# Semaphore ordering of the two one-hot index lookups inside the block-wise top-k of the PEER layer

A Trainium2 kernel in raw Bass, reviewed for correctness before it was run.

## The reference

~~~python
import numpy as np
import jax
import jax.numpy as jnp
def _softmax(x, axis=-1):
    return jax.nn.softmax(x, axis=axis)
def _gelu(x):
    return jax.nn.gelu(x, approximate=True)
def _silu(x):
    return jax.nn.silu(x)
def _sigmoid(x):
    return jax.nn.sigmoid(x)
def _layernorm(x, axis=-1, eps=1e-05):
    m = jnp.mean(x, axis=axis, keepdims=True)
    v = jnp.var(x, axis=axis, keepdims=True)
    return (x - m) / jnp.sqrt(v + eps)
def _scatter_add(tgt, idx, src, axis=0):
    return tgt.at[idx].add(src)
def _segment_sum(src, seg, n):
    return jax.ops.segment_sum(src, seg, n)
kernel_name = 'mk_adaln_ffn_d2_seqx_r4_a8d453'
def setup_inputs(seed: int=0):
    np.random.seed(seed)
    _w = jnp.asarray
    def _rec_inputs():
        import jax
        import jax.numpy as jnp
        _rk = jax.random.key(seed)
        x = -0.0002928 + 1 * jax.random.normal(jax.random.fold_in(_rk, 1), (16, 256, 256), jnp.float32)
        _lenS = 256 - jax.random.randint(jax.random.fold_in(_rk, 7), (16,), 0, max(1, 256 // 4) + 1, jnp.int32)
        _lenS2 = 256 - jax.random.randint(jax.random.fold_in(_rk, 8), (16,), 0, max(1, 256 // 4) + 1, jnp.int32)
        cond_1024 = 0.0061147 + 1.02565 * jax.random.normal(jax.random.fold_in(_rk, 11), (16, 256), jnp.float32)
        return (x, cond_1024)
    x, cond_1024 = _rec_inputs()
    def _L0_cond_setup():
        import jax, jax.numpy as jnp
        import numpy as np
        D, HS, HE, E, K = (256, 512, 256, 8, 2)
        B, T = (4, 256)
        N_SHARED = 1
        key = jax.random.key(seed)
        ks = jax.random.split(key, 9)
        g = lambda k, shape, s: jax.random.normal(k, shape, jnp.float32) * s
        return {'x': g(ks[0], (B, T, D), 1.0), 't_emb': g(ks[1], (B, D), 1.0), 'router_W': g(ks[2], (2 * D, E), 0.01), 'router_bias': jnp.zeros((E,), jnp.float32), 'w1': g(ks[3], (D, HS), 0.02), 'w3': g(ks[4], (D, HS), 0.02), 'w2': g(ks[5], (HS, D), 0.02), 'W1e': g(ks[6], (E, D, HE), 0.02), 'W2e': g(ks[7], (E, HE, D), 0.02)}
    _L0_cond_all = _L0_cond_setup()
    _L0_cond_in = {k: v for k, v in _L0_cond_all.items() if k in ('router_W', 'router_bias', 'w1', 'w3', 'w2', 'W1e', 'W2e')}
    del _L0_cond_all
    def _L0_ffn_setup():
        import jax, jax.numpy as jnp
        import numpy as np
        TOPK = 8
        BN_EPS = 1e-05
        key = jax.random.key(seed)
        ks = jax.random.split(key, 5)
        b, n, d = (2, 256, 256)
        h, nk, kd = (8, 64, 128)
        ne = nk * nk
        scale = 0.02
        return {'inputs': jax.random.normal(ks[0], (b, n, d), jnp.float32), 'gamma': jnp.ones((d,), jnp.float32), 'beta': jnp.zeros((d,), jnp.float32), 'w_q': jax.random.normal(ks[1], (2 * h * kd, d), jnp.float32) * scale, 'keys': jax.random.normal(ks[2], (h, nk, 2, kd), jnp.float32) * scale, 'key_in': jax.random.normal(ks[3], (ne, d), jnp.float32) * scale, 'key_out': jax.random.normal(ks[4], (ne, d), jnp.float32) * scale}
    _L0_ffn_all = _L0_ffn_setup()
    _L0_ffn_in = {k: v for k, v in _L0_ffn_all.items() if k in ('gamma', 'beta', 'w_q', 'keys', 'key_in', 'key_out')}
    del _L0_ffn_all
    def _L1_cond_setup():
        import jax, jax.numpy as jnp
        import numpy as np
        import math
        D = 256
        H = 256
        key = jax.random.key(seed)
        k1, k2, k3, k4 = jax.random.split(key, 4)
        x = jax.random.normal(k1, (64, 128, D), dtype=jnp.float32)
        h0 = jax.random.normal(k2, (64, H), dtype=jnp.float32)
        Wx = jax.random.normal(k3, (D, 4 * H), dtype=jnp.float32) / math.sqrt(D)
        Wh = jax.random.normal(k4, (H, 4 * H), dtype=jnp.float32) / math.sqrt(H)
        b = jnp.zeros((4 * H,), dtype=jnp.float32)
        return {'x': x, 'h0': h0, 'Wx': Wx, 'Wh': Wh, 'b': b}
    _L1_cond_all = _L1_cond_setup()
    _L1_cond_in = {k: v for k, v in _L1_cond_all.items() if k in ('Wx', 'Wh', 'b')}
    del _L1_cond_all
    def _L1_ffn_setup():
        import jax, jax.numpy as jnp
        import numpy as np
        D = 256
        H = 16
        DK = D // H
        E = 8
        DFF = 4 * D
        TOPK = 2
        EPS = 1e-05
        def _layernorm(x, g, b):
            m = jnp.mean(x, axis=-1, keepdims=True)
            v = jnp.mean(jnp.square(x - m), axis=-1, keepdims=True)
            return (x - m) * jax.lax.rsqrt(v + EPS) * g + b
        key = jax.random.key(seed)
        ks = jax.random.split(key, 16)
        s_in = 1.0 / np.sqrt(D)
        s_ff = 1.0 / np.sqrt(DFF)
        return {'x': jax.random.normal(ks[0], (2, 512, D), dtype=jnp.float32), 'ln1_g': jnp.ones((D,), jnp.float32), 'ln1_b': jnp.zeros((D,), jnp.float32), 'w_qkv': jax.random.normal(ks[1], (D, 3 * D), jnp.float32) * s_in, 'b_qkv': jnp.zeros((3 * D,), jnp.float32), 'w_o': jax.random.normal(ks[2], (D, D), jnp.float32) * s_in, 'b_o': jnp.zeros((D,), jnp.float32), 'ln2_g': jnp.ones((D,), jnp.float32), 'ln2_b': jnp.zeros((D,), jnp.float32), 'gate_w': jax.random.normal(ks[3], (D, E), jnp.float32) * s_in, 'gate_b': jnp.zeros((E,), jnp.float32), 'W1': jax.random.normal(ks[4], (E, D, DFF), jnp.float32) * s_in, 'b1': jnp.zeros((E, DFF), jnp.float32), 'W2': jax.random.normal(ks[5], (E, DFF, D), jnp.float32) * s_ff, 'b2': jnp.zeros((E, D), jnp.float32)}
    _L1_ffn_all = _L1_ffn_setup()
    _L1_ffn_in = {k: v for k, v in _L1_ffn_all.items() if k in ('ln1_g', 'ln1_b', 'w_qkv', 'b_qkv', 'w_o', 'b_o', 'ln2_g', 'ln2_b', 'gate_w', 'gate_b', 'W1', 'b1', 'W2', 'b2')}
    del _L1_ffn_all
    return {'x': x, 'cond_1024': cond_1024, 'L0_cond_router_W': _L0_cond_in['router_W'], 'L0_cond_router_bias': _L0_cond_in['router_bias'], 'L0_cond_w1': _L0_cond_in['w1'], 'L0_cond_w3': _L0_cond_in['w3'], 'L0_cond_w2': _L0_cond_in['w2'], 'L0_cond_W1e': _L0_cond_in['W1e'], 'L0_cond_W2e': _L0_cond_in['W2e'], 'L0_ffn_gamma': _L0_ffn_in['gamma'], 'L0_ffn_beta': _L0_ffn_in['beta'], 'L0_ffn_w_q': _L0_ffn_in['w_q'], 'L0_ffn_keys': _L0_ffn_in['keys'], 'L0_ffn_key_in': _L0_ffn_in['key_in'], 'L0_ffn_key_out': _L0_ffn_in['key_out'], 'L1_cond_Wx': _L1_cond_in['Wx'], 'L1_cond_Wh': _L1_cond_in['Wh'], 'L1_cond_b': _L1_cond_in['b'], 'L1_ffn_ln1_g': _L1_ffn_in['ln1_g'], 'L1_ffn_ln1_b': _L1_ffn_in['ln1_b'], 'L1_ffn_w_qkv': _L1_ffn_in['w_qkv'], 'L1_ffn_b_qkv': _L1_ffn_in['b_qkv'], 'L1_ffn_w_o': _L1_ffn_in['w_o'], 'L1_ffn_b_o': _L1_ffn_in['b_o'], 'L1_ffn_ln2_g': _L1_ffn_in['ln2_g'], 'L1_ffn_ln2_b': _L1_ffn_in['ln2_b'], 'L1_ffn_gate_w': _L1_ffn_in['gate_w'], 'L1_ffn_gate_b': _L1_ffn_in['gate_b'], 'L1_ffn_W1': _L1_ffn_in['W1'], 'L1_ffn_b1': _L1_ffn_in['b1'], 'L1_ffn_W2': _L1_ffn_in['W2'], 'L1_ffn_b2': _L1_ffn_in['b2']}
def reference(x, cond_1024, L0_cond_router_W, L0_cond_router_bias, L0_cond_w1, L0_cond_w3, L0_cond_w2, L0_cond_W1e, L0_cond_W2e, L0_ffn_gamma, L0_ffn_beta, L0_ffn_w_q, L0_ffn_keys, L0_ffn_key_in, L0_ffn_key_out, L1_cond_Wx, L1_cond_Wh, L1_cond_b, L1_ffn_ln1_g, L1_ffn_ln1_b, L1_ffn_w_qkv, L1_ffn_b_qkv, L1_ffn_w_o, L1_ffn_b_o, L1_ffn_ln2_g, L1_ffn_ln2_b, L1_ffn_gate_w, L1_ffn_gate_b, L1_ffn_W1, L1_ffn_b1, L1_ffn_W2, L1_ffn_b2):
    import jax
    import jax.numpy as jnp
    def _L0_cond_ref(x, t_emb, router_W, router_bias, w1, w3, w2, W1e, W2e):
        import jax, jax.numpy as jnp
        import numpy as np
        D, HS, HE, E, K = (256, 512, 256, 8, 2)
        B, T = (4, 256)
        N_SHARED = 1
        Bb, Tt, C = x.shape
        xf = x.reshape(-1, C)
        tf = jnp.broadcast_to(t_emb[:, None, :], (Bb, Tt, C)).reshape(-1, C)
        N = xf.shape[0]
        shared = jax.nn.silu(xf @ w1) * (xf @ w3) @ w2
        s = jax.nn.sigmoid((jnp.concatenate([xf, tf], axis=-1) @ router_W).astype(jnp.float32))
        sel_scores = s + router_bias
        _, topk_idx = jax.lax.top_k(sel_scores, K)
        s_sel = jnp.take_along_axis(s, topk_idx, axis=1)
        denom = s_sel.sum(axis=1, keepdims=True)
        gates = jnp.where(denom > 1e-09, s_sel / (denom + 1e-09), 1.0 / K).astype(x.dtype)
        combine = jnp.zeros((N, E), x.dtype).at[jnp.arange(N)[:, None], topk_idx].add(gates)
        h = jax.nn.gelu(jnp.einsum('nc,ech->enh', xf, W1e), approximate=False)
        y = jnp.einsum('enh,ehc->enc', h, W2e)
        routed = jnp.einsum('ne,enc->nc', combine, y)
        return ((shared + routed) / (N_SHARED + K)).reshape(Bb, Tt, C)
    def _L0_ffn_ref(inputs, gamma, beta, w_q, keys, key_in, key_out):
        import jax, jax.numpy as jnp
        import numpy as np
        TOPK = 8
        BN_EPS = 1e-05
        b, n, d = inputs.shape
        h, nk, _, kd = keys.shape
        k = TOPK
        x = inputs.reshape(b * n, d)
        mu = jnp.mean(x, axis=0)
        var = jnp.mean(jnp.square(x - mu), axis=0)
        xn = (x - mu) * jax.lax.rsqrt(var + BN_EPS) * gamma + beta
        q = (xn @ w_q.T).reshape(b, n, 2, h, kd).transpose(2, 0, 1, 3, 4)
        sim = jnp.einsum('pbnhd,hkpd->pbnhk', q, keys)
        s, i = jax.lax.top_k(sim, k)
        sx, sy = (s[0], s[1])
        ix, iy = (i[0], i[1])
        all_scores = (sx[..., :, None] + sy[..., None, :]).reshape(b, n, h, k * k)
        all_idx = (ix[..., :, None] * nk + iy[..., None, :]).reshape(b, n, h, k * k)
        scores, pk = jax.lax.top_k(all_scores, k)
        idx = jnp.take_along_axis(all_idx, pk, axis=-1)
        w_down = key_in[idx]
        w_up = key_out[idx]
        o = jnp.einsum('bnd,bnhkd->bnhk', inputs, w_down)
        o = jax.nn.gelu(o, approximate=False) * jax.nn.softmax(scores, axis=-1)
        return jnp.einsum('bnhk,bnhkd->bnd', o, w_up)
    def _L1_cond_ref(x, h0, Wx, Wh, b):
        import jax, jax.numpy as jnp
        import numpy as np
        import math
        D = 256
        H = 256
        Hdim = h0.shape[1]
        xW = jnp.einsum('ntd,dk->ntk', x, Wx) + b
        c0 = jnp.zeros_like(h0)
        def step(carry, xw_t):
            prev_h, prev_c = carry
            a = xw_t + prev_h @ Wh
            i = jax.nn.sigmoid(a[:, :Hdim])
            f = jax.nn.sigmoid(a[:, Hdim:2 * Hdim])
            o = jax.nn.sigmoid(a[:, 2 * Hdim:3 * Hdim])
            g = jnp.tanh(a[:, 3 * Hdim:])
            next_c = f * prev_c + i * g
            next_h = o * jnp.tanh(next_c)
            return ((next_h, next_c), next_h)
        xW_t = jnp.swapaxes(xW, 0, 1)
        _, hs = jax.lax.scan(step, (h0, c0), xW_t)
        hn = jnp.swapaxes(hs, 0, 1)
        return hn
    def _L1_ffn_ref(x, ln1_g, ln1_b, w_qkv, b_qkv, w_o, b_o, ln2_g, ln2_b, gate_w, gate_b, W1, b1, W2, b2):
        import jax, jax.numpy as jnp
        import numpy as np
        D = 256
        H = 16
        DK = D // H
        E = 8
        DFF = 4 * D
        TOPK = 2
        EPS = 1e-05
        def _layernorm(x, g, b):
            m = jnp.mean(x, axis=-1, keepdims=True)
            v = jnp.mean(jnp.square(x - m), axis=-1, keepdims=True)
            return (x - m) * jax.lax.rsqrt(v + EPS) * g + b
        B, S, _ = x.shape
        h = _layernorm(x, ln1_g, ln1_b)
        qkv = h @ w_qkv + b_qkv
        q, k, v = jnp.split(qkv, 3, axis=-1)
        q = q.reshape(B, S, H, DK)
        k = k.reshape(B, S, H, DK)
        v = v.reshape(B, S, H, DK)
        scores = jnp.einsum('bqhd,bkhd->bhqk', q, k) / np.sqrt(DK)
        attn = jax.nn.softmax(scores, axis=-1)
        o = jnp.einsum('bhqk,bkhd->bqhd', attn, v).reshape(B, S, D)
        x = x + o @ w_o + b_o
        h = _layernorm(x, ln2_g, ln2_b).reshape(B * S, D)
        logits = h @ gate_w + gate_b
        topv, topi = jax.lax.top_k(logits, TOPK)
        gw = jax.nn.softmax(topv, axis=-1)
        ew = jnp.sum(jax.nn.one_hot(topi, E, dtype=h.dtype) * gw[..., None], axis=1)
        hid = jax.nn.relu(jnp.einsum('td,edf->etf', h, W1) + b1[:, None, :])
        out_e = jnp.einsum('etf,efd->etd', hid, W2) + b2[:, None, :]
        moe = jnp.einsum('etd,te->td', out_e, ew)
        return x + moe.reshape(B, S, D)
    x = x + _L0_ffn_ref(_L0_cond_ref(x, cond_1024, L0_cond_router_W, L0_cond_router_bias, L0_cond_w1, L0_cond_w3, L0_cond_w2, L0_cond_W1e, L0_cond_W2e), L0_ffn_gamma, L0_ffn_beta, L0_ffn_w_q, L0_ffn_keys, L0_ffn_key_in, L0_ffn_key_out)
    x = x + _L1_ffn_ref(_L1_cond_ref(x, cond_1024, L1_cond_Wx, L1_cond_Wh, L1_cond_b), L1_ffn_ln1_g, L1_ffn_ln1_b, L1_ffn_w_qkv, L1_ffn_b_qkv, L1_ffn_w_o, L1_ffn_b_o, L1_ffn_ln2_g, L1_ffn_ln2_b, L1_ffn_gate_w, L1_ffn_gate_b, L1_ffn_W1, L1_ffn_b1, L1_ffn_W2, L1_ffn_b2)
    return x
_drawn_inputs = setup_inputs
def setup_inputs(seed=0):
    import zlib
    import numpy as np
    out = dict(_drawn_inputs(seed))
    spreads = {'L0_cond_router_bias': (0.0, 0.8),
     'L0_ffn_gamma': (1.0, 0.6),
     'L0_ffn_beta': (0.0, 0.8),
     'L1_cond_b': (0.0, 0.1),
     'L1_ffn_ln1_g': (1.0, 0.2),
     'L1_ffn_ln1_b': (0.0, 0.1),
     'L1_ffn_b_qkv': (0.0, 0.1),
     'L1_ffn_b_o': (0.0, 0.1),
     'L1_ffn_ln2_g': (1.0, 0.2),
     'L1_ffn_ln2_b': (0.0, 0.1),
     'L1_ffn_gate_b': (0.0, 0.1),
     'L1_ffn_b1': (0.0, 0.525),
     'L1_ffn_b2': (0.0, 0.369)}
    factors = {'L0_cond_router_W': 8.0,
     'L0_cond_w1': 8.0,
     'L0_cond_w3': 8.0,
     'L0_cond_w2': 8.0,
     'L0_cond_W1e': 8.0,
     'L0_cond_W2e': 8.0,
     'L0_ffn_w_q': 8.0,
     'L0_ffn_keys': 8.0,
     'L0_ffn_key_in': 8.0,
     'L0_ffn_key_out': 8.0}
    for name, (base, spread) in spreads.items():
        noise = np.random.default_rng([zlib.crc32(name.encode()), seed]).standard_normal(out[name].shape)
        drawn = base * np.exp(spread * noise) if base else spread * noise
        out[name] = jnp.asarray(drawn.astype(out[name].dtype))
    for name, factor in factors.items():
        out[name] = (out[name] * factor).astype(out[name].dtype)
    return out
~~~

## The kernel before

This version failed with a data race:

~~~text
RaceCondition: Single-core race (core 0)
WRITE(arena) without proper synchronization with prior op READ(arena) which is DVE instruction #523, but this WRITE is only synchronized with DVE instructions through #522.
Prior Instruction I-37282 : DVE TensorReduce wait:S[tk]>=11 out=[dt.float32@arena_set+38560:[[53200, 128], [1, 64]]] in=[dt.float32@arena_set+16544:[[53200, 128], [8, 64], [1, 8]]] op=AluOpType.add axis=AxisListType.X  update:S[tk]++1
Current Instruction I-37283 : DVE TensorTensor out=[dt.float32@arena_set+16544:[[53200, 128], [1, 512]]] in=[dt.float32@arena_set+38496:[[53200, 128], [1, 64], [0, 8]], dt.float32@arena_set+128:[[53200, 128], [0, 64], [1, 8]]] op=AluOpType.is_equal  update:S[tk]++1
~~~

Parts that the change does not touch are left out, as marked.

~~~python
import concourse.bass as bass
from concourse import mybir
from contextlib import ExitStack
NB, T, D = 16, 256, 256
N = NB * T
class Arena:
    def __init__(self, t, words):
        self.t, self.words, self.at = t, words, 0
    def take(self, *dims, dt=None):
        n = 1
        for d in dims:
            n *= d
        half = dt is not None and mybir.dt.size(dt) == 2
        w = (n + 1) // 2 if half else n
        w = (w + 7) // 8 * 8
        v = self.t[:, self.at:self.at + w]
        self.at += w
        assert self.at <= self.words, (self.at, self.words)
        if dt is not None:
            v = v.bitcast(dt)
        v = v[:, 0:n]
        if len(dims) == 2:
# ... lines 23 to 28 left out
class Sems(dict):
    def __init__(self, nc, ctx):
        self.nc, self.ctx = nc, ctx
    def __missing__(self, name):
        self[name] = self.ctx.enter_context(self.nc.semaphore(name))
        return self[name]
def build(nc, I, out):
    f32, f16, bf16, u32 = mybir.dt.float32, mybir.dt.float16, mybir.dt.bfloat16, mybir.dt.uint32
    ALU, ACT, AX = mybir.AluOpType, mybir.ActivationFunctionType, mybir.AxisListType
    WORDS = 53200
    ctx = ExitStack()
    with ctx:
        s = Sems(nc, ctx)
        arena = Arena(ctx.enter_context(nc.sbuf_tensor("arena", [128, WORDS], f32)), WORDS)
        ps = ctx.enter_context(nc.psum_tensor("ps", [128, 4096], f32))
        x1d = nc.dram_tensor("x1_scratch", [T, NB, D], f32, kind="Internal").ap()
        x2d = nc.dram_tensor("x2_scratch", [32, 128, D], f32, kind="Internal").ap()
        xsd = nc.dram_tensor("xs_scratch", [9216, D], f32, kind="Internal").ap()
        ysd = nc.dram_tensor("ys_scratch", [9216, D], f32, kind="Internal").ap()
# ... lines 48 to 61 left out
        NBK = 72
# ... lines 63 to 66 left out
        def assign_vector(e, d, k, o1, o2, oo, cum, tot, pre_, cnt8, cntu, nb8, end8, cmp_, sf, eidf):
            e.wait_ge(d, k)
            e.tensor_tensor(oo, o1, o2, ALU.add).then_inc(d, 1)
            e.wait_ge(s["as_cum"], 1 if k == 12 else 2)
            e.tensor_copy(cum, bank(6)[:, 0:256].rearrange("p (a b) -> p a b", b=8)).then_inc(d, 1)
            e.wait_ge(s["as_tot"], 1 if k == 12 else 2)
            e.tensor_copy(tot, bank(7)[:, 0:256].rearrange("p (a b) -> p a b", b=8)).then_inc(d, 1)
            e.wait_ge(d, k + 3)
# ... lines 75 to 139 left out
        NXA = 8
# ... lines 141 to 143 left out
        TL = take(8)
# ... lines 145 to 156 left out
        def shared_tensor(e, n):
            x_ = xT[:, :, 512 * n:512 * n + 512]
            e.wait_ge(s[f"x_in{n}"], 16)
            for c in range(4):
                u, i = 2 * (c % 2), 4 * n + c
                for w, b, freed in ((w1, u, "sh_si"), (w3, u + 1, "sh_hs")):
                    if i >= 2:
                        e.wait_ge(s[freed], i - 1)
                    if n == 5 and c < 2:
                        e.wait_ge(s["a_hb" if c == 0 else "a_hid"], NBK)
                    e.matmul(bank(b), w[:, 0, 128 * c:128 * c + 128], x_[:, 0, :], start=True, stop=False)
                    e.matmul(bank(b), w[:, 1, 128 * c:128 * c + 128], x_[:, 1, :], start=False, stop=True
# ... lines 169 to 426 left out
            e.dma_start(iota8, I["iota8"]).then_inc(s["rw"], 16)
            e.dma_start(cT, I["condT"]).then_inc(s["rw"], 16)
            e.dma_start(rW, I["rW"]).then_inc(s["rw"], 16)
            e.dma_start(rb, I["rb"]).then_inc(s["rw"], 16)
            for i in range(8):
                e.dma_start(xT[:, :, 512 * i:512 * i + 512], I["xT"][:, :, 512 * i:512 * i + 512]).then_inc(s[f"x_in{i}"], 16)
            e.wait_ge(s["x_in1"], 16)
            e.dma_start(w1, I["w1"]).then_inc(s["shw"], 16)
            e.dma_start(w3, I["w3"]).then_inc(s["shw"], 16)
            e.dma_start(w2, I["w2"]).then_inc(s["shw"], 16)
            e.dma_start(tri, I["tri"]).then_inc(s["tri"], 16)
            e.dma_start(i72, I["iota72"]).then_inc(s["tri"], 16)
            e.wait_ge(s["zt"], 1)
            e.wait_ge(s["x_in7"], 16)
            xsz = xsd.rearrange("(p n) d -> p (n d)", p=128)
            for i in range(8):
                e.dma_start(xsz[:, 2304 * i:2304 * i + 2304], zt).then_inc(s["zero"], 16)
            e.dma_start(xtok, I["xtb"].rearrange("m p d -> p m d")).then_inc(s["xtok"], 16)
            e.wait_ge(s["xtok"], 16)
            e.dma_start(W1e.rearrange("p e (a b) -> p e a b", a=2), I["W1e"]).then_inc(s["we"], 16)
            e.dma_start(W2e.rearrange("p e (a b) -> p e a b", a=2), I["W2e"]).then_inc(s["we"], 16)
            e.wait_ge(s["scatter"], 1024)
            e.wait_ge(s["zero"], 128)
            for n in range(7):
                expert_load_sync(e, n)
            for n in range(NBK + 1):
                if n:
                    expert_store_sync(e, n - 1)
                if n + 7 < NBK:
                    expert_load_sync(e, n + 7)
            e.wait_ge(s["sh_dn"], 16)
            e.dma_start(wq, I["wq"]).then_inc(s["wqk"], 16)
            e.dma_start(kT, I["keysT"]).then_inc(s["wqk"], 16)
            e.dma_start(Wh, I["Wh"]).then_inc(s["wx"], 16)
        wq, kT, Wh = take_at(after_a, 16, 256), take_at(after_a + 4096, 16, 64), take_at(after_a + 5120, 2, 1024)
        kin, kout = take_at(after_a + 8192, 32 * 2 * 128).rearrange("p (k j d) -> p k j d", k=2, j=32), \
            take_at(after_a + 16384, 32, 256)
        wr_ = take_at(after_a + 24576, 2, 1024)
        arena.at = WORDS - 7360
        ga, ba, mv = take(2), take(2), take(2, 2)
        a_, b_ = take(2), take(2)
        Kc, Wx = take(2, 1024), take(2, 1024)
        W3 = take(3, 2, 1024, dt=bf16)
        lb, h0 = take(8), take(2, 16)
        def prep_tensor(e):
            e.wait_ge(s["wqk"], 32)
            for c in range(2):
                for g in range(16):
                    b = 2 * c + g // 8
                    m = e.matmul(bank(b)[:, 64 * (g % 8):64 * (g % 8) + 64], wq[:, g, 128 * c:128 * c + 128], kT[:, g, :],
                                 start=True, stop=True)
                    if g % 8 == 7:
                        m.then_inc(s["kc_mm"], 1)
        def prep_scalar(e):
            e.wait_ge(s["ones"], 1)
            e.wait_ge(s["ab"], 1)
            e.activation(a_, mv[:, :, 1], ACT.Sqrt, bias=epst).then_inc(s["a_sq"], 1)
        def prep_vector(e):
            ab, w = s["ab"], s["w3"]
            e.tensor_copy(mv, mv0).then_inc(ab, 1)
            e.wait_ge(s["a_sq"], 1)
            e.reciprocal(a_, a_).then_inc(ab, 1)
            e.wait_ge(s["gb"], 32)
            e.wait_ge(ab, 2)
            e.tensor_tensor(a_, a_, ga, ALU.mult).then_inc(ab, 1)
            e.wait_ge(ab, 3)
            e.tensor_tensor(b_, mv[:, :, 0], a_, ALU.mult).then_inc(ab, 1)
            e.wait_ge(ab, 4)
            e.tensor_tensor(b_, ba, b_, ALU.subtract).then_inc(ab, 1)
            for i in range(4):
                e.wait_ge(s["kc_mm"], i + 1)
                e.tensor_copy(Kc[:, i // 2, 512 * (i % 2):512 * (i % 2) + 512], bank(i)).then_inc(s["kc"], 1)
            e.wait_ge(s["wx"], 64)
            e.tensor_scalar(Wx[:, :, 768:1024], Wx[:, :, 768:1024], 2.0, None, ALU.mult).then_inc(w, 1)
            e.tensor_scalar(lb[:, 6:8], lb[:, 6:8], 2.0, None, ALU.mult).then_inc(w, 1)
            e.tensor_scalar(Wh[:, :, 0:768], Wh[:, :, 0:768], 0.5, None, ALU.mult).then_inc(w, 1)
            e.wait_ge(w, 3)
            e.tensor_copy(W3[:, 0], Wh).then_inc(w, 1)
            e.wait_ge(w, 4)
            e.tensor_tensor(wr_, Wh, W3[:, 0], ALU.subtract).then_inc(w, 1)
            e.wait_ge(w, 5)
            e.tensor_copy(W3[:, 1], wr_).then_inc(w, 1)
            e.wait_ge(w, 6)
            e.tensor_tensor(W3[:, 2], wr_, W3[:, 1], ALU.subtract).then_inc(w, 1)
            e.tensor_scalar(h0, h0, 2.0, None, ALU.mult).then_inc(w, 1)
        def prep_sync(e):
            e.dma_start(ga, I["gamma"]).then_inc(s["gb"], 16)
            e.dma_start(ba, I["beta"]).then_inc(s["gb"], 16)
            e.dma_start(Wx, I["Wx"]).then_inc(s["wx"], 16)
            e.dma_start(lb, I["lb"]).then_inc(s["wx"], 16)
            e.dma_start(h0, I["h0T"]).then_inc(s["wx"], 16)
            e.dma_start(kin, I["kinT"]).then_inc(s["kin"], 16)
            e.dma_start(kout, I["kout"]).then_inc(s["kout"], 16)
        arena.at = after_a
        iot = take(32, 64, dt=f16)
        G = take(32, 128)
        Y12 = take(2, 32, 64, dt=f16)
        pr, eq = take(8, 8, 8), take(64, 8)
        assert arena.at == after_a + 8192
        arena.at = after_a + 24576
        X = take(128, 64, dt=f16)
        xn = take(2, 128)
        S8, I8, I8f = take(16, 8), take(16, 8, dt=u32), take(16, 8)
        sc, pk = take(8, 8), take(8, 8, dt=u32)
        ab, abf = take(2, 64, dt=u32), take(2, 64)
        ixy = take(2, 64)
        ge, es, ss = take(64), take(8, 8), take(8)
        Z = take(3, 2, 64)
        R3 = take(3, 64)
        xh16 = take(4, 64, dt=f16)
        xl16, wv = take(64, dt=f16), take(2, 64, dt=f16)
        xr = take(2, 256)
        x1 = take(2, 256)
        xW = take(2, 8, 8, 16)
        cst, gt, pre_g = take(2, 16), take(2, 8, 16), take(8, 16)
        m1, m2, th, hr = take(2, 16), take(2, 16), take(2, 16), take(2, 16)
        h3 = take(2, 2, 3, 16, dt=bf16)
        assert arena.at <= WORDS - 7360
        NBLK = 32
        prf = pr.rearrange("p a b c -> p a (b c)")
        io8_64 = iota8.unsqueeze(1).to_broadcast([128, 64, 8])
        eqh = eq.rearrange("p (h r) a -> p h r a", h=8)
        gate_ps = bank(6)[:, 0:384].rearrange("p (c s) -> p c s", c=8)
        STEP_AT = {"W1": 0, "W5": 1, "J0": 2, "J3": 3, "J6": 4, "J9": 5, "J12": 6, "J15": 7}
        def dup(v):
            return v.unsqueeze(1).to_broadcast([128, 2, 64])
        def step_at(blk, place):
            t = 8 * blk - 10 + STEP_AT[place] if blk and place in STEP_AT else -1
            return range(t, t + 1) if t >= 0 else ()
        def gdense_tensor(e, blk, jp):
            b, g = 2 + jp % 2, 16 * blk + jp
            if g >= 2:
                e.wait_ge(s["G"], g - 1)
            for i in range(2):
                for k in range(2):
                    m = e.matmul(bank(b)[:, 128 * i:128 * i + 128], kin[:, k, 2 * jp + i, :],
                                 xcT[:, k, 128 * blk:128 * blk + 128], start=(k == 0), stop=(k == 1))
            m.then_inc(s["gd"], 1)
        def gdense_scalar(e, blk, jp):
            e.wait_ge(s["gd"], 16 * blk + jp + 1)
            if blk:
                e.wait_ge(s["om"], 16 * (blk - 1) + jp + 1)
            e.activation(G[:, 2 * jp:2 * jp + 2, :], bank(2 + jp % 2)[:, 0:256].rearrange("p (a b) -> p a b", a=2),
                         ACT.Gelu).then_inc(s["G"], 1)
        def sim_norm_scalar(e, blk):
            if blk:
                e.wait_ge(s["sim"], 2 * blk)
            for c in range(2):
                a = e.activation(xn[:, c, :], xcT[:, c, 128 * blk:128 * blk + 128], ACT.Identity, bias=b_[:, c:c + 1],
                                 scale=a_[:, c:c + 1])
            a.then_inc(s["xn"], 1)
        def sim_tensor(e, blk, h):
            e.wait_ge(s["xn"], blk + 1)
            if blk:
                e.wait_ge(s["tk"], 22 * (blk - 1) + 2)
                if h == 0:
                    e.wait_ge(s["zv"], 6 * (blk - 1) + 2)
            e.matmul(bank(h), xn[:, 0, :], Kc[:, 0, 512 * h:512 * h + 512], start=True, stop=False)
            e.matmul(bank(h), xn[:, 1, :], Kc[:, 1, 512 * h:512 * h + 512], start=False, stop=True).then_inc(s["sim"], 1)
        def topk_vector(e, blk, piece):
            tk, k = s["tk"], 22 * blk
            if piece < 4:
                if piece == 0:
                    e.wait_ge(s["sim"], 2 * blk + 2)
                for g in range(4 * piece, 4 * piece + 4):
                    m = e.max(S8[:, g, :], ps[:, 64 * g:64 * g + 64])
                if piece == 3:
                    m.then_inc(tk, 1)
            elif piece < 8:
                if piece == 4:
                    e.wait_ge(tk, k + 1)
                for g in range(4 * piece - 16, 4 * piece - 12):
                    m = e.max_index(I8[:, g, :], S8[:, g, :], ps[:, 64 * g:64 * g + 64])
                if piece == 7:
                    m.then_inc(tk, 1)
            elif piece == 8:
                e.wait_ge(tk, k + 2)
                e.tensor_copy(I8f, I8).then_inc(tk, 1)
                e.tensor_tensor(pr, S8[:, 0:8, :].unsqueeze(3).to_broadcast([128, 8, 8, 8]),
                                S8[:, 8:16, :].unsqueeze(2).to_broadcast([128, 8, 8, 8]), ALU.add).then_inc(tk, 1)
            elif piece == 9:
                e.wait_ge(tk, k + 4)
                for h in range(8):
                    m = e.max(sc[:, h, :], prf[:, h, :])
                m.then_inc(tk, 1)
            elif piece == 10:
                e.wait_ge(tk, k + 5)
                for h in range(8):
                    m = e.max_index(pk[:, h, :], sc[:, h, :], prf[:, h, :])
                m.then_inc(tk, 1)
                e.tensor_tensor(es, sc, sc[:, :, 0:1].to_broadcast([128, 8, 8]), ALU.subtract).then_inc(tk, 1)
            elif piece < 13:
                q = piece - 11
                if q == 0:
                    e.wait_ge(tk, k + 6)
                    e.tensor_scalar(ab[:, 0], pk.rearrange("p a b -> p (a b)"), 3, None, ALU.logical_shift_right)
                    e.tensor_scalar(ab[:, 1], pk.rearrange("p a b -> p (a b)"), 7, None, ALU.bitwise_and).then_inc(tk, 1)
                    e.wait_ge(tk, k + 8)
                    e.tensor_copy(abf, ab).then_inc(tk, 1)
                    e.wait_ge(tk, k + 9)
                e.tensor_tensor(eq, abf[:, q].unsqueeze(2).to_broadcast([128, 64, 8]), io8_64, ALU.is_equal).then_inc(tk, 1)
                e.wait_ge(tk, k + 10 + 3 * q)
                e.tensor_tensor(eqh, eqh, I8f[:, 8 * q:8 * q + 8, :].unsqueeze(2).to_broadcast([128, 8, 8, 8]), ALU.mult
                                ).then_inc(tk, 1)
                e.wait_ge(tk, k + 11 + 3 * q)
                e.tensor_reduce(ixy[:, q], eq, AX.X, ALU.add).then_inc(tk, 1)
            else:
                e.wait_ge(tk, k + 15)
                e.tensor_scalar(ge, ixy[:, 1], 32.0, None, ALU.is_ge).then_inc(tk, 1)
                e.wait_ge(tk, k + 16)
                if blk:
                    e.wait_ge(s["zt"], blk)
                e.scalar_tensor_tensor(Z[:, 0], dup(ixy[:, 0]), 2.0, dup(ge), ALU.mult, ALU.add).then_inc(tk, 1)
                e.scalar_tensor_tensor(Z[:, 1], dup(ge), -32.0, dup(ixy[:, 1]), ALU.mult, ALU.add).then_inc(tk, 1)
                e.wait_ge(s["es"], blk + 1)
                e.tensor_reduce(ss, es, AX.X, ALU.add).then_inc(tk, 1)
                e.wait_ge(tk, k + 19)
                e.reciprocal(ss, ss).then_inc(tk, 1)
                e.wait_ge(tk, k + 20)
                e.tensor_tensor(es, es, ss.unsqueeze(2).to_broadcast([128, 8, 8]), ALU.mult).then_inc(tk, 1)
                e.wait_ge(tk, k + 21)
                e.tensor_copy(Z[:, 2], dup(es.rearrange("p a b -> p (a b)"))).then_inc(tk, 1)
        def topk_scalar(e, blk):
            e.wait_ge(s["tk"], 22 * blk + 7)
            e.activation(es, es, ACT.Exp).then_inc(s["es"], 1)
        def ztrans_tensor(e, blk):
            e.wait_ge(s["tk"], 22 * blk + 22)
            for i in range(3):
                m = e.transpose(bank(0)[:, 128 * i:128 * i + 128], Z[:, i].rearrange("p a b -> p (a b)"), ident)
            m.then_inc(s["z_tr"], 1)
        def ztrans_vector(e, blk):
            zv, k = s["zv"], 6 * blk
            tp = bank(0)[:, 0:384].rearrange("p (a b) -> p a b", a=3)
            e.wait_ge(s["z_tr"], blk + 1)
            e.tensor_copy(R3[0:64], tp[0:64, :, 0:64]).then_inc(zv, 1)
            e.tensor_copy(R3[64:128], tp[64:128, :, 64:128]).then_inc(zv, 1)
            e.wait_ge(zv, k + 2)
            for i in range(4):
                x = e.tensor_scalar(xh16[:, i], R3[:, 0], -32.0 * i, None, ALU.add)
            x.then_inc(zv, 1)
            e.tensor_copy(xl16, R3[:, 1]).then_inc(zv, 1)
            e.tensor_copy(wv[:, 0], R3[:, 2]).then_inc(zv, 1)
            e.wait_ge(zv, k + 5)
            e.tensor_tensor(wv[:, 1], R3[:, 2], wv[:, 0], ALU.subtract).then_inc(zv, 1)
        def onehot_vector(e, blk, piece):
            if piece < 4:
                if piece == 0:
                    e.wait_ge(s["iot"], 16)
                    e.wait_ge(s["zv"], 6 * blk + 6)
                    if blk:
                        e.wait_ge(s["wg"], 8 * blk)
                e.tensor_tensor(X[:, 32 * piece:32 * piece + 32, :], iot,
                                xh16[:, piece].unsqueeze(1).to_broadcast([128, 32, 64]), ALU.is_equal)
            elif piece == 4:
                e.tensor_tensor(Y12[:, 1], iot, xl16.unsqueeze(1).to_broadcast([128, 32, 64]), ALU.is_equal
                                ).then_inc(s["xy"], 1)
            else:
                i = piece - 5
                e.wait_ge(s["xy"], 3 * blk + 1 + i)
                e.tensor_tensor(Y12[:, i], Y12[:, 1], wv[:, i].unsqueeze(1).to_broadcast([128, 32, 64]), ALU.mult
                                ).then_inc(s["xy"], 1)
        def wgroup_tensor(e, blk, n):
            p0, g = 64 * (n % 2), 8 * blk + n
            if n == 0:
                e.wait_ge(s["xy"], 3 * blk + 3)
            if g >= 2:
                e.wait_ge(s["A"], g - 1)
            for q in range(16):
                tk = 16 * (n // 2) + q
                for i in range(2):
                    m = e.matmul(bank(4 + n % 2)[:, 32 * q:32 * q + 32], X[p0:p0 + 64, :, tk], Y12[p0:p0 + 64, i, :, tk],
                                 start=(i == 0), stop=(i == 1))
            m.then_inc(s["wg"], 1)
        def wgroup_vector(e, blk, n):
            gv = G[:, :, 64 * (n % 2) + 16 * (n // 2):64 * (n % 2) + 16 * (n // 2) + 16]
            e.wait_ge(s["wg"], 8 * blk + n + 1)
            e.wait_ge(s["G"], 16 * blk + 16)
            e.tensor_tensor(gv, gv, bank(4 + n % 2).rearrange("p (t j) -> p j t", j=32), ALU.mult).then_inc(s["A"], 1)
        def outmm_tensor(e, blk, jp):
            if jp == 0:
                e.wait_ge(s["A"], 8 * blk + 8)
                if blk:
                    e.wait_ge(s["xWd"], 2 * blk)
            for j in (2 * jp, 2 * jp + 1):
                m = e.matmul(bank(7)[:, 0:256], G[:, j, :], kout[:, j, :], start=(j == 0), stop=(j == 31))
            m.then_inc(s["om"], 1)
        def x1_vector(e, blk):
            bb = blk % 2
            e.wait_ge(s["om"], 16 * blk + 16)
            e.wait_ge(s[f"xr{bb}"], 16 * (blk // 2 + 1))
            if blk >= 2:
                e.wait_ge(s[f"x1s{bb}"], 16 * (blk // 2))
                e.wait_ge(s["x1tr"], blk - 1)
            e.tensor_tensor(x1[:, bb], bank(7)[:, 0:256], xr[:, bb], ALU.add).then_inc(s["x1"], 1)
        def x1_sync(e, blk):
            bb = blk % 2
            e.wait_ge(s["x1"], blk + 1)
            e.dma_start(x1d[8 * blk:8 * blk + 8].rearrange("t b d -> (t b) d"), x1[:, bb]).then_inc(s[f"x1s{bb}"], 16)
            if blk + 2 < NBLK:
                e.dma_start(xr[:, bb, :], I["xtb"][blk + 2]).then_inc(s[f"xr{bb}"], 16)
        def x1_tensor(e, blk):
            e.wait_ge(s["x1"], blk + 1)
            e.transpose(bank(7)[:, 256:384], x1[:, blk % 2, 0:128], ident)
            e.transpose(bank(7)[:, 384:512], x1[:, blk % 2, 128:256], ident).then_inc(s["x1tr"], 1)
        def x1_scalar(e, blk):
            e.wait_ge(s["x1tr"], blk + 1)
            e.activation(xcT[:, :, 128 * blk:128 * blk + 128], bank(7)[:, 256:512].rearrange("p (a b) -> p a b", a=2),
                         ACT.Copy).then_inc(s["x1T"], 1)
        def xw_tensor(e, blk, hb):
            if hb == 0:
                e.wait_ge(s["x1T"], blk + 1)
            else:
                e.wait_ge(s["xWd"], 2 * blk + 1)
            for c in range(4):
                for k in range(2):
                    m = e.matmul(bank(7)[:, 128 * c:128 * c + 128], Wx[:, k, 512 * hb + 128 * c:512 * hb + 128 * c + 128],
                                 xcT[:, k, 128 * blk:128 * blk + 128], start=(k == 0), stop=(k == 1))
            m.then_inc(s["xw"], 1)
        def xw_vector(e, blk, hb):
            e.wait_ge(s["xw"], 2 * blk + hb + 1)
            if hb == 0 and blk >= 2:
                e.wait_ge(s["st"], 8 * blk - 8)
            e.tensor_tensor(xW[:, blk % 2, :, 4 * hb:4 * hb + 4, :], bank(7).rearrange("p (c t b) -> p t c b", c=4, b=16),
                            lb[:, 4 * hb:4 * hb + 4].unsqueeze(1).unsqueeze(3).to_broadcast([128, 8, 4, 16]), ALU.add
                            ).then_inc(s["xWd"], 1)
        def step_tensor(e, t):
            n = t % 2
            e.wait_ge(s["lv"], 4 + 9 * t)
            for w in range(3):
                for c in range(8):
                    for k in range(2):
                        e.matmul(gate_ps[:, c, 16 * w:48], W3[:, w, k, 128 * c:128 * c + 128],
                                 h3[:, n, k, 0:3 - w, :].rearrange("p a b -> p (a b)"), start=((w, c, k) == (0, 0, 0)),
                                 stop=False)
            if t % 8 == 0:
                e.wait_ge(s["xWd"], 2 * (t // 8) + 2)
            e.matmul(gate_ps[:, :, 0:16], ident, xW[:, t // 8 % 2, t % 8], start=False, stop=True).then_inc(s["st"], 1)
        def step_scalar(e, t):
            e.wait_ge(s["lv"], 5 + 9 * t)
            e.activation(gt[:, t % 2], pre_g, ACT.Tanh, scale=0.5).then_inc(s["gt"], 1)
            e.wait_ge(s["lv"], 8 + 9 * t)
            e.activation(th, cst, ACT.Tanh, scale=0.5).then_inc(s["th"], 1)
        def step_vector(e, t):
            lv, k, g, n1 = s["lv"], 4 + 9 * t, gt[:, t % 2], (t + 1) % 2
            ho = xcT[:, :, 16 * t:16 * t + 16]
            e.wait_ge(s["st"], t + 1)
            e.tensor_reduce(pre_g, bank(6)[:, 0:384].rearrange("p (c s b) -> p c b s", c=8, s=3), AX.X, ALU.add
                            ).then_inc(lv, 1)
            e.wait_ge(s["gt"], t + 1)
            e.scalar_tensor_tensor(m1, g[:, 2:4], 1.0, cst, ALU.add, ALU.mult).then_inc(lv, 1)
            e.scalar_tensor_tensor(m2, g[:, 0:2], 1.0, g[:, 6:8], ALU.add, ALU.mult).then_inc(lv, 1)
            e.wait_ge(lv, k + 3)
            e.scalar_tensor_tensor(cst, m1, 0.5, m2, ALU.mult, ALU.add).then_inc(lv, 1)
            e.wait_ge(s["th"], t + 1)
            e.scalar_tensor_tensor(h3[:, n1, :, 0], g[:, 4:6], 1.0, th, ALU.add, ALU.mult).then_inc(lv, 1)
            e.scalar_tensor_tensor(ho, g[:, 4:6], 1.0, th, ALU.add, ALU.mult).then_inc(lv, 1)
            e.wait_ge(lv, k + 6)
            e.tensor_tensor(hr, ho, h3[:, n1, :, 0], ALU.subtract).then_inc(lv, 1)
            e.wait_ge(lv, k + 7)
            e.tensor_copy(h3[:, n1, :, 1], hr).then_inc(lv, 1)
            e.wait_ge(lv, k + 8)
            e.tensor_tensor(h3[:, n1, :, 2], hr, h3[:, n1, :, 1], ALU.subtract).then_inc(lv, 1)
        def peer_tensor(e):
            e.wait_ge(s["kc"], 4)
            sim_tensor(e, 0, 0)
            sim_tensor(e, 0, 1)
            e.wait_ge(s["kin"], 16)
            for jp in range(16):
                gdense_tensor(e, 0, jp)
            ztrans_tensor(e, 0)
            e.wait_ge(s["kout"], 16)
            for blk in range(NBLK):
                for n in range(8):
                    wgroup_tensor(e, blk, n)
                    if blk + 1 < NBLK and n < 2:
                        sim_tensor(e, blk + 1, n)
                    for t in step_at(blk, f"W{n}"):
                        step_tensor(e, t)
                    if blk and n == 1:
                        x1_tensor(e, blk - 1)
                    if blk and n in (3, 7):
                        xw_tensor(e, blk - 1, n // 5)
                for jp in range(16):
                    outmm_tensor(e, blk, jp)
                    if blk + 1 < NBLK:
                        gdense_tensor(e, blk + 1, jp)
                        if jp == 8:
                            ztrans_tensor(e, blk + 1)
                    for t in step_at(blk, f"J{jp}"):
                        step_tensor(e, t)
            x1_tensor(e, NBLK - 1)
            xw_tensor(e, NBLK - 1, 0)
            xw_tensor(e, NBLK - 1, 1)
            for t in range(8 * NBLK - 10, 8 * NBLK):
                step_tensor(e, t)
        def peer_scalar(e):
            e.wait_ge(s["ab"], 5)
            sim_norm_scalar(e, 0)
            sim_norm_scalar(e, 1)
            topk_scalar(e, 0)
            for jp in range(16):
# ... lines 828 to 910 left out
        NP, PL, NU = 7, 5, 256
        Pp = [take(2, 256) for _ in range(NP)]
        PT = [take(4, 128) for _ in range(NP)]
# ... lines 914 to 918 left out
        NXB = 4
        xb = [take(256) for _ in range(NXB)]
        def norm1_tensor(e, m, b):
            if m >= 4:
                e.wait_ge(s["n1_cp"], m if m > 4 else 2)
            for c in range(2):
                x = e.transpose(bank(b)[:, 128 * c:128 * c + 128], hT[:, c, 128 * (m % 2):128 * (m % 2) + 128, m // 2], ident)
# ... lines 926 to 937 left out
        def norm1_end_vector(e, m0, m1_):
            e.wait_ge(s["n1_sq"], 1 if m0 == 0 else 2)
            e.reciprocal(rstd[:, m0:m1_], rstd[:, m0:m1_]).then_inc(s["n1_rc"], 1)
        def pre_tensor(e, sq, piece):
# ... lines 942 to 951 left out
            elif 2 <= piece < 6:
# ... lines 953 to 955 left out
                elif piece < 5:
                    e.wait_ge(s["p_k"], 2 * sq + piece - 2)
                else:
                    e.wait_ge(s["p_q"], 2 * sq + 1)
                for k in range(2):
                    m = e.matmul(bank(0)[:, 0:256], wqkv[:, k, 128 * c:128 * c + 128], h1T[:, k], start=(k == 0), stop=(k == 1))
                m.then_inc(s["p_mm"], 1)
            elif 6 <= piece < 8:
                j = piece - 6
                if j == 0:
                    e.wait_ge(s["p_q"], 2 * sq + 2)
                else:
                    e.wait_ge(s["p_vv"], 2 * sq + 1)
                for k in range(2):
# ... lines 970 to 987 left out
        def pre_vector(e, sq, piece):
            i = sq % 2
            if piece == 0:
                e.wait_ge(s["n1_rc"], 1 if sq < 2 else 2)
                if sq:
                    e.wait_ge(s["p_tr"], sq)
# ... lines 994 to 1336 left out
        def up_tensor(e, n):
# ... lines 1338 to 1340 left out
            for f in range(8):
                b = 2 + 2 * i + f // 4
                if n >= 2 and f % 4 == 0:
                    e.wait_ge(s["hid_v" if f == 0 else "hid_a"], n - 1)
                for k in range(2):
                    m = e.matmul(bank(b)[:, 128 * (f % 4):128 * (f % 4) + 128], Wb1[i][:, k, 128 * f:128 * f + 128], hb[i][:, k],
# ... lines 1347 to 1551 left out
def layout(i):
# ... lines 1553 to 1560 left out
    d = {
        "xT": kp(np.ascontiguousarray(x.transpose(2, 1, 0)).reshape(256, N), 2),
        "xtb": np.ascontiguousarray(x.transpose(1, 0, 2)).reshape(32, 128, 256),
        "condT": np.ascontiguousarray(np.tile(cT, (1, 1, 8))),
# ... lines 1565 to 1591 left out
        "iota72": np.tile(np.arange(72, dtype=np.float32), (128, 1)),
        "iota8": np.tile(np.arange(8, dtype=np.float32), (128, 1)),
# ... lines 1594 to 1597 left out
def kernel(**inputs):
# ... lines 1599 to 1603 left out
    for name, a in layout({k: np.asarray(v) for k, v in inputs.items()}).items():
        a = np.ascontiguousarray(a)
        arrays[f"in_{name}"] = a
        ins[name] = nc.dram_tensor(f"in_{name}", a.shape, mybir.dt.from_np(a.dtype), kind="ExternalInput").ap()
    out = nc.dram_tensor("out_0", (NB, T, D), mybir.dt.float32, kind="ExternalOutput").ap()
# ... lines 1609 to 1612 left out
~~~

## The change

The top-k stage turns each of the 64 selected pair positions into a first and a second key index. It compares the position's high or low bits with an iota, multiplies by the candidate indices and sums over the last axis. Both lookups use the one scratch buffer `eq`, and they run as pieces 11 and 12 so that other vector work can go between them. The change makes the second lookup wait for the first lookup's reduction before it refills the buffer.

~~~diff
--- before.py
+++ after.py
@@ -623,8 +623,10 @@
                     e.tensor_scalar(ab[:, 1], pk.rearrange("p a b -> p (a b)"), 7, None, ALU.bitwise_and).then_inc(tk, 1)
                     e.wait_ge(tk, k + 8)
                     e.tensor_copy(abf, ab).then_inc(tk, 1)
                     e.wait_ge(tk, k + 9)
+                else:
+                    e.wait_ge(tk, k + 12)
                 e.tensor_tensor(eq, abf[:, q].unsqueeze(2).to_broadcast([128, 64, 8]), io8_64, ALU.is_equal).then_inc(tk, 1)
                 e.wait_ge(tk, k + 10 + 3 * q)
                 e.tensor_tensor(eqh, eqh, I8f[:, 8 * q:8 * q + 8, :].unsqueeze(2).to_broadcast([128, 8, 8, 8]), ALU.mult
                                 ).then_inc(tk, 1)
~~~

## The check

The check is the build for the chip, then a run in the instruction-level simulator with its race detector on. The run must end, and the outputs must be finite and agree with the reference within bounds. The ways it can end:

A. it passes
B. a data race: two accesses to the same memory (SBUF, PSUM or DRAM) that nothing orders, a PSUM bank conflict among them
C. a semaphore race: a wait that different increments can meet, or an increment or clear that is not ordered with a wait and can change what the wait sees
D. deadlock or hang: instructions wait on each other for ever, whether the build finds the cycle, the simulator stops, or the run times out
E. NaN or inf turns up in an output or on the way
F. wrong values: finite, but they differ from the reference by more than the check allows
G. a read of memory that was never written or still holds another tile's data, or an access out of bounds
H. the build refuses the kernel: no space, an operand or instruction that the hardware rules do not allow, or a check of the builder such as low-precision accumulation
I. the chip stops the program with an error

## The review, before the run

**The changed lines.** Counts of `tk` per block, with k = 22·blk:
- Pieces 3 and 7 give k+1 and k+2. Piece 8 gives k+3 and k+4, piece 9 k+5, piece 10 k+6 and k+7.
- Piece 11: `ab` reaches k+8, `abf` k+9, `eq` k+10, `eqh` k+11, the reduce k+12.
- Piece 12 now waits k+12, then gives k+13, k+14 and k+15. Its inner waits, `k + 10 + 3 * q` and `k + 11 + 3 * q`, are k+13 and k+14.
- Piece 13 waits k+15 and ends at k+22.

The new wait names exactly the TensorReduce in the report. It is met by earlier instructions of the same queue, so it cannot block. The reported race is closed.

**Other reuse on the vector engine, checked safe**
- `I8f`, `pr`, `sc`, `ab`, `abf`, `ixy`, `ge` and `ss`: last block's readers are covered by this block's piece-4 wait at k+1 or by later waits.
- `es`: Exp waits `22 * blk + 7`, and the vector engine waits `s["es"]`.
- `R3`, `xh16`, `wv`: the `zv` waits, then `xy`, then PE's `wg` and `z_tr` order the next block.
- `X`, `Y12`: `wait_ge(s["wg"], 8 * blk)` precedes the refill.
- `step_vector`: the waits at k+3, k+6, k+7, k+8 and on `st`, `gt`, `th` cover `m1`, `m2`, `cst`, `hr` and `h3`. The last `hr` reader is ordered through PE's wait at `4 + 9 * t`.

**PSUM, checked safe**
- Banks 0 and 1: `sim_tensor` waits `22 * (blk - 1) + 2`, and `zv` for bank 0.
- Banks 2/3 and 4/5: waits `G` at g-1 and `A` at g-1.
- Bank 6: the `lv` wait covers the previous reduction. The single start clears the bank, and later columns overwrite, then accumulate.
- Bank 7: the chain `xWd`, `om`, `x1`, `x1tr`, `x1T`, `xw` is complete.

**Least trusted place: the guard on `Z` in piece 13.** It reads `if blk: e.wait_ge(s["zt"], blk)`. The reader to be guarded is PE's transpose of `Z`, but `ztrans_tensor` signals `m.then_inc(s["z_tr"], 1)`, and `ztrans_vector` waits `s["z_tr"], blk + 1`. No visible instruction of this stage increments `zt`.

The other visible use of `zt` is in the first phase. The sync queue does `e.wait_ge(s["zt"], 1)` before copying the zero tile `zt` into `xsd`. That looks like a single increment when the tile has been filled.

Worked by block, if `zt` stays at 1:
- Block 0 has no wait.
- Block 1 needs `zt` ≥ 1, already met. `Z` is probably safe anyway, because the vector queue should have passed `ztrans_vector(0)`, whose `z_tr` wait orders the transpose.
- Block 2 needs `zt` ≥ 2, which never comes.

The vector queue would then stop before `Z[:, 0]` is written. `tk` never reaches 66, so `ztrans_tensor(2)` on PE never passes its wait `22 * blk + 22`. PE, scalar and sync stop behind it. The loop needs `zt` up to 31, so a zero fill split into a few instructions would only delay the stop.

The previous run stopped in block 0 (`wait:S[tk]>=11` with k = 0), so this wait had never been exercised.

**What could come first or save it.** The issue order in `peer_vector` and the loads in `peer_sync` are not shown. One unseen order is `X` over `wr_`, both at `after_a + 24576`. The last reader of `wr_` makes `w3` 7, and `prep_vector` waits only to 6. A missing wait there would be a race in block 0. A hidden per-block increment of `zt` would remove the hang, but nothing shown suggests one.

Shapes, dtypes and operand rules in the changed area are the same as in the version that already built. Numerics matter only if the run ends.

Chances: A 9%, B 19%, C 3%, D 60%, E 1%, F 4%, G 2%, H 1%, I 1%.

Forecast: D

## The result

The version deadlocked.

~~~text
DeadlockException: Deadlock detected!
simulate(): machine quiescent with 54 timeline(s) still parked — deadlock:
  core 0 I-2750: parked on DeviceAcquire { device: Engine { engine: PE, component: WAIT_STAGE }, role: OTHER, parts: DeviceParts { mask: 65535, mode: 0 } }
  core 0 I-2750: parked on SemWait { wait: SyncWait { sync_type: semaphore, id: 150, ant_name: Some("tk"), wait_mode: sem_ge_imm, wait_value: Some(66), wait_reg: None }, receive_overhead_ns: 29 }
  core 0 I-2751: parked on DeviceAcquire { device: Engine { engine: PE, component: WAIT_STAGE }, role: OTHER, parts: DeviceParts { mask: 65535, mode: 0 } }
  core 0 I-2752: parked on DeviceAcquire { device: Engine { engine: PE, component: WAIT_STAGE }, role: OTHER, parts: DeviceParts { mask: 65535, mode: 0 } }
  core 0 I-2753: parked on DeviceAcquire { device: Engine { engine: PE, component: WAIT_STAGE }, role: OTHER, parts: DeviceParts { mask: 65535, mode: 0 } }
  core 0 I-2754: parked on DeviceAcquire { device: Engine { engine: PE, component: WAIT_STAGE }, role: OTHER, parts: DeviceParts { mask: 65535, mode: 0 } }
  core 0 I-2756: parked on DeviceAcquire { device: Engine { engine: PE, component: WAIT_STAGE }, role: OTHER, parts: DeviceParts { mask: 65535, mode: 0 } }
  core 0 I-2757: parked on DeviceAcquire { device: Engine { engine: PE, component: WAIT_STAGE }, role: OTHER, parts: DeviceParts { mask: 65535, mode: 0 } }
  core 0 I-2758: parked on DeviceAcquire { device: Engine { engine: PE, component: WAIT_STAGE }, role: OTHER, parts: DeviceParts { mask: 65535, mode: 0 } }
  core 0 I-2763: parked on DeviceAcquire { device: Engine { engine: PE, component: ISSUE_QUEUE }, role: OTHER, parts: DeviceParts { mask: 65535, mode: 0 } }
  core 0 I-37600: parked on SemWait { wait: SyncWait { sync_type: semaphore, id: 218, ant_name: Some("zt"), wait_mode: sem_ge_imm, wait_value: Some(2), wait_reg: None }, receive_overhead_ns: 7 }
  core 0 I-37601: parked on DeviceAcquire { device: Engine { engine: DVE, component: WAIT_STAGE }, role: OTHER, parts: DeviceParts { mask: 65535, mode: 0 } }
  core 0 I-37603: parked on DeviceAcquire { device: Engine { engine: DVE, component: WAIT_STAGE }, role: OTHER, parts: DeviceParts { mask: 65535, mode: 0 } }
  core 0 I-37605: parked on DeviceAcquire { device: Engine { engine: DVE, component: WAIT_STAGE }, role: OTHER, parts: DeviceParts { mask: 65535, mode:
~~~

## The repair

A later version passed the same check. Against the failing version:

~~~diff
--- before.py
+++ after.py
@@ -631,19 +631,19 @@
                 e.tensor_tensor(eqh, eqh, I8f[:, 8 * q:8 * q + 8, :].unsqueeze(2).to_broadcast([128, 8, 8, 8]), ALU.mult
                                 ).then_inc(tk, 1)
                 e.wait_ge(tk, k + 11 + 3 * q)
                 e.tensor_reduce(ixy[:, q], eq, AX.X, ALU.add).then_inc(tk, 1)
             else:
                 e.wait_ge(tk, k + 15)
                 e.tensor_scalar(ge, ixy[:, 1], 32.0, None, ALU.is_ge).then_inc(tk, 1)
                 e.wait_ge(tk, k + 16)
                 if blk:
-                    e.wait_ge(s["zt"], blk)
+                    e.wait_ge(s["z_tr"], blk)
                 e.scalar_tensor_tensor(Z[:, 0], dup(ixy[:, 0]), 2.0, dup(ge), ALU.mult, ALU.add).then_inc(tk, 1)
                 e.scalar_tensor_tensor(Z[:, 1], dup(ge), -32.0, dup(ixy[:, 1]), ALU.mult, ALU.add).then_inc(tk, 1)
                 e.wait_ge(s["es"], blk + 1)
                 e.tensor_reduce(ss, es, AX.X, ALU.add).then_inc(tk, 1)
                 e.wait_ge(tk, k + 19)
                 e.reciprocal(ss, ss).then_inc(tk, 1)
                 e.wait_ge(tk, k + 20)
                 e.tensor_tensor(es, es, ss.unsqueeze(2).to_broadcast([128, 8, 8]), ALU.mult).then_inc(tk, 1)
                 e.wait_ge(tk, k + 21)
~~~

## Why

**The fault.** In the last piece of `topk_vector` the vector engine holds `if blk: e.wait_ge(s["zt"], blk)` before it rewrites `Z`. The reader to be guarded is the transpose in `ztrans_tensor`, which signals `m.then_inc(s["z_tr"], 1)` once per block. `zt` belongs to the first phase, where the sync queue does `e.wait_ge(s["zt"], 1)` before it copies the zero tile. The line that increments `zt` is left out. The message bounds its value: the wait for 1 in block 1 was met and the wait for 2 was not, so `zt` stood at 1.

`Sems.__missing__` makes a semaphore for any name. A wait under the wrong name therefore built without complaint.

**The order of events.**
- Block 0 skips the wait. Block 1 needs 1 and passes on the old increment.
- In block 2, k = 44. The instruction that writes `ge` brings `tk` to 60.
- The vector queue then meets the wait for `zt` ≥ 2. The message shows this as I-37600, parked on `zt` with `wait_value: Some(2)`.
- Six vector instructions that follow would take `tk` from 60 to 66: two for `Z`, the `ss` reduction, the reciprocal, the `es` product and the copy to `Z[:, 2]`.
- On PE, `ztrans_tensor` for block 2 waits `22 * blk + 22` = 66. That is I-2750, parked on `tk` with `wait_value: Some(66)`.

In code order, the `zt` wait stands before the six increments on the vector queue, and the transpose on PE waits for the last of them. In the lines shown the circle does not close: PE waits for the vector queue, and the vector queue waits for an increment that no printed instruction gives. The other printed instructions queue for a stage of PE or DVE. The rest of the 54 are cut off.

**The change under review.** The added `e.wait_ge(tk, k + 12)` has no part in the deadlock. Earlier instructions of the same queue meet it, and the run went past it in blocks 0, 1 and 2. It removed the race, whose `S[tk]>=11` places it in block 0. The earlier run stopped there, so it never reached the `zt` wait of this piece.

**The repair.** It changes one line, to `e.wait_ge(s["z_tr"], blk)`. `z_tr` gains one per block from `ztrans_tensor`, so the value `blk` means that the transpose of the previous block has read `Z`. That transpose's own wait is for 22·blk increments of `tk`, all made before this block, and on PE it stands before the `sim` matmuls that this block's top-k waits for first. The wait is both the right guard and one that is met, so this is a cure. The version with it passed.

**Is the guard needed?** The visible lines suggest it adds nothing.
- `topk_vector` for a block starts by waiting for both `sim` increments of that block.
- On PE, those matmuls stand behind `wgroup_tensor` of the previous block, which waits `3 * blk + 3` on `xy`.
- Those `xy` increments come from `onehot_vector`, whose first piece waits `6 * blk + 6` on `zv`, and so from `ztrans_vector`, which waits for `z_tr`.

With the pieces taken in order, deleting the wait would also remove the hang (not run). The order in `peer_vector` is left out, so this is not settled.

## On a chip

The same program would hang on a chip, because a semaphore wait above any value that will be reached is never met there either; this rests on the code and on the Trainium skill's page "Debugging Trainium Hangs", which lists unsatisfiable semaphore waits as a cause of kernel hangs. By that page the execute would be reported as `NRT_TIMEOUT` or status 1204.

## The review in hindsight

The forecast and the cause were right. The deciding step was to ask which instruction increments the semaphore named in the `Z` guard: the transpose signals `z_tr`, while `zt` has a first-phase meaning. Working the wait by block then gave block 2, `zt` ≥ 2 and `tk` ≥ 66, the two values in the message. It also used the `S[tk]>=11` of the earlier report to see that this wait had never been exercised.

One real flaw lies in the race that it left open: "`prep_vector` waits only to 6. A missing wait there would be a race in block 0." Visible lines close it. `sim_tensor` for block 0 needs the `kc` increments of `prep_vector`, and top-k needs `sim`, so the whole of `prep_vector` stands earlier in the vector queue. The earlier report counts synchronisation by instruction number on the engine ("through #522"), so the later `zv` wait before `X` is written covers the last read of `wr_`. The later version passed with that code as it was. Part of the 19% for a data race was therefore not needed.

Likewise "`Z` is probably safe anyway" could have been made firmer through the `sim`, `xy` and `zv` chain.

## What to carry to other kernels

For every wait in a loop, find the instruction that increments that semaphore and compare its increments per trip with the value waited for. A wrong name that already exists for another purpose can pass on the first trips and stop only later, here in block 2. When a run stopped at an early fault, the code after that point has not been tested, so a correct fix there calls for a review of the later waits too. Where semaphores are created on first use by name, a wrong name need not raise an error at build.
